# A change to a kernel

A Trainium2 kernel in raw Bass. Each change is traced through the code before it is run; then its result is given, and at the end why.

## The inputs

From the reference program:

~~~python
kernel_name = 'mk_decoder_postln_d1_seqx_r8_f45a67'
~~~

The reference program's inputs, by name, type and shape:

~~~text
x: float32 [64, 64, 128]
ctx_1024: float32 [64, 64, 128]
L0_attn_w_qc: float32 [128, 32]
L0_attn_w_qup: float32 [32, 512]
L0_attn_w_k: float32 [128, 64]
L0_attn_w_v: float32 [128, 64]
L0_attn_g_qnorm: float32 [64]
L0_attn_g_knorm: float32 [64]
L0_attn_w_gate: float32 [64, 3]
L0_attn_b_gate: float32 [3]
L0_attn_sink_logit: float32 [8]
L0_attn_w_out_group: float32 [2, 256, 64]
L0_attn_w_out: float32 [128, 128]
L0_xattn_Wq: float32 [128, 128]
L0_xattn_bq: float32 [128]
L0_xattn_Wk: float32 [128, 128]
L0_xattn_bk: float32 [128]
L0_xattn_Wv: float32 [128, 128]
L0_xattn_bv: float32 [128]
L0_xattn_Wo: float32 [128, 128]
L0_xattn_bo: float32 [128]
L0_ffn_norm_scale: float32 [128]
L0_ffn_gate_w: float32 [128, 8]
L0_ffn_gate_b: float32 [8]
L0_ffn_mlp1_w: float32 [8, 128, 512]
L0_ffn_mlp1_b: float32 [8, 512]
L0_ffn_mlp2_w: float32 [8, 256, 128]
L0_ffn_mlp2_b: float32 [8, 128]
~~~

## The kernel

This version passes the check below. Parts that the changes do not touch are left out, as marked.

~~~python
import math
import numpy as np
import concourse.bass as bass
from concourse import mybir
from concourse.alu_op_type import AluOpType as ALU
from contextlib import ExitStack
F32 = mybir.dt.float32
BF16 = mybir.dt.bfloat16
F32R = mybir.dt.float32r
U32 = mybir.dt.uint32
I32 = mybir.dt.int32
HIGH = 0xFFFFF000
ACT = mybir.ActivationFunctionType
AX = mybir.AxisListType
P = 128
T = 64
NEG = -1.0e30
CAP = 4096
TRASH = 2 * CAP
ONE, PLACE, WEIGHT, ROW = P, P + 1, P + 2, P + 3
# ... lines 21 to 23 left out
GATED = P + 8
# ... lines 25 to 32 left out
        self.eng, self.sem, self.n, self.shift = eng, sem, 0, None
# ... lines 34 to 41 left out
class Tile:
    def __init__(self, at, lag):
        i, u, unroll, tiles = at
        self.i, self.c, self.unroll = i, u - lag, unroll
        self.static = isinstance(i, int)
        self.t = i * unroll + self.c
        self.live = not self.static or 0 <= self.t < tiles
        self.u2, self.u4 = self.c % 2, self.c % 4
    def wait(self, eng, sem, per=1):
        eng.wait_ge(sem, (self.t + 1) * per)
    def free(self, eng, sem, ahead, per=1):
        if not self.static or self.t >= ahead:
            eng.wait_ge(sem, (self.t + 1 - ahead) * per)
    def ring(self, sems, back=0):
        return sems[(self.c - back) % len(sems)]
    def wait_ring(self, eng, sems, per, back=0):
        if not self.static or self.t >= back:
            n = len(sems)
            eng.wait_ge(self.ring(sems, back), (self.i * (self.unroll // n) + (self.c - back) // n + 1) * per)
def both(eng, own, cross, offset, tiles):
    at = lambda s: (s // 4, s % 4, 4, tiles)
# ... lines 63 to 72 left out
    at = lambda s: (s // 4, s % 4, 4, tiles)
# ... lines 74 to 91 left out
TABLES = {"table": 2 * 64 + 2 * 64 + 1 + 3 + 3 + 8 + 32 + 32 + 4 * 69 + P, "table64": 512 + 2 * P, "table32": P + 512}
# ... lines 93 to 95 left out
def attention(nc, ctx, ps, x, xT, table, table64, table32, v_dram, x1, tiles, later, disp):
    H, D, W = 8, 64, 69
    GW = 4 * W
    def sb(name, shape, dt=F32):
        return ctx.enter_context(nc.sbuf_tensor("a_" + name, shape, dt))
# ... lines 101 to 107 stand in the diff
    tb, KB, kd, qT, VB = columns(later.high, 9 * 32, 4 * W, 4 * D, 8 * P, 8 * P)
# ... lines 109 to 115 stand in the diff
    ta, tb = (v.rearrange("p (h d) -> p h d", h=9) for v in (ta, tb))
    KB = KB.rearrange("p (b q w) -> p b q w", b=2, q=2)
    kd = kd.rearrange("p (b h d) -> p b h d", b=2, h=2)
    qT = qT.rearrange("p (b c n) -> p b c n", b=2, c=4)
    VB = VB.rearrange("p (b q n) -> p b q n", b=4, q=2)
    E = later.weights.rearrange("p (b h d) -> p b h d", b=4, h=H)
    wqkv = tab[:, 0:640]
    gq, gk, gqc, wgate, bg, snk, cos, sin, maskf, idf = columns(
        tab[:, 640:], D, D, 1, 3, 3, H, 32, 32, GW, P)
    wogT, wout = (v.rearrange("p (g f) -> p g f", g=2) for v in columns(tab64[:, :], 512, 2 * P))
    wqcT, wqup = columns(tab32[:, :], P, H * D)
    gg = sb("gg", [P, 2, D])
# ... lines 128 to 133 left out
    s5 = sb("s5", [P, 2, H, 5])
    gl = sb("gl", [P, H, 3])
    nbg = sb("nbg", [P, 3])
    nb = sb("nb", [P, 2, H])
    u3 = sb("u3", [P, H, 3])
    mc = sb("mc", [P, H])
    arg = sb("arg", [P, 2, H, 7])
    ex = sb("ex", [P, 2, H, 7])
    den = sb("den", [P, 2, H, 3])
    dg = sb("dg", [P, H, 3])
    rdg = sb("rdg", [P, H, 3])
    dd = sb("dd", [P, H, 3])
    gs = sb("gs", [P, H])
    wt = sb("wt", [P, H, 3])
    pa = sb("pa", [P, 2, H])
    pc = sb("pc", [P, 2, H, 2])
# ... lines 150 to 155 left out
    ps_qk = flat[:, 0:9 * D].rearrange("p (h d) -> p h d", d=D)
    ps_qkv = flat[:, 0:10 * D].rearrange("p (h d) -> p h d", d=D)
    ps_y = ps[:, 1, 256:256 + P]
    ps_qT, ps_kT = ps[:, 2, :], ps[:, 3, 0:P]
    ps_S = ps[:, 4:6, 0:GW]
    ps_Sh = ps_S.rearrange("p a (h w) -> p a h w", w=W)
    ps_mx = ps[:, 4, 320:320 + H]
    ps_PT, ps_mT = ps[:, 6, :], ps[:, 7, :]
# ... lines 164 to 171 stand in the diff
    turned, qT_copied, kT_copied, k_means = sem("turned"), sem("qT_copied"), sem("kT_copied"), sem("k_means")
    scored, maxed, exped, args, small_exp = sem("scored"), sem("maxed"), sem("exped"), sem("args"), sem("small_exp")
    mixing, mixed, P_turned, PT_copied = sem("mixing"), sem("mixed"), sem("P_turned"), sem("PT_copied")
    summed, mT_copied, y_done, y_added = sem("summed"), sem("mT_copied"), sem("y_done"), sem("y_added")
# ... lines 176 to 182 left out
    def sync(sp):
        sp.dma_start(tab32[:, :], table32).then_inc(factors_in, 16)
        loads = [(tab[:, 512:], table), (tab64[:, :], table64)]
# ... lines 186 to 188 left out
        def load(t):
            if t >= 4:
                sp.wait_ge(projected, t - 3)
            sp.dma_start(xTt[:, t % 4, :], xT[:, t * P:t * P + P]).then_inc(xT_in[t % 4], 16)
        load(0)
        load(1)
        def slot(at):
# ... lines 196 to 201 stand in the diff
                    sp.wait_ge(later.cleared, 9)
                dst, src = later.loads[n]
                sp.dma_start(dst, src).then_inc(later.loaded, 16)
            if a.live and 6 <= a.t < 6 + later.FILLS:
# ... lines 206 to 212 left out
            b = Tile(at, 1)
            if b.live:
                b.wait(sp, kqv_copied)
                sp.dma_start(v_dram[bass.ds(b.t * P, P), :], qk[:, b.u4, 9, :]).then_inc(b.ring(v_kept), 16)
            e = Tile(at, 5)
            if e.live:
                e.wait_ring(sp, v_kept, 16)
                e.free(sp, summed, 4)
                for h in range(2):
# ... lines 222 to 231 stand in the diff
                sp.dma_start(x1[bass.ds(g.t * P, P), :], xo[:, g.u2, :]).then_inc(g.ring(stored), 16)
        return slot
    def tensor(pe):
        pe.wait_ge(factors_in, 16)
# ... lines 236 to 238 left out
        def output_product():
            for c in range(4):
                g, f = c // 2, (c % 2) * P
                last = nc.tensor.matmul(ps_mT[:, c * P:(c + 1) * P], wogT[:, g, f:f + P], wout[:, g, :],
                                        start=True, stop=True)
            last.then_inc(prods, 1)
        def slot(at):
            a, d, e, h, k = (Tile(at, n) for n in (0, 3, 4, 7, 8))
            if h.live:
                h.wait(pe, mixed)
                h.free(pe, PT_copied, 1)
                for c in range(4):
                    last = nc.tensor.transpose(
                        ps_PT[:, c * P:(c + 1) * P],
                        Pm[:, h.u2, 2 * c:2 * c + 2, :].rearrange("p h d -> p (h d)"), idf[:, :])
                last.then_inc(P_turned, 1)
            if e.live:
# ... lines 256 to 259 left out
                e.free(pe, exped, 1)
                for j in range(2):
                    nc.tensor.matmul(ps_S[:, j, :], idb[:, :], maskb[:, :], start=True, stop=False,
                                     skip_group_check=True)
                for c in range(4):
                    for g in range(2):
                        for q in range(2):
                            last = nc.tensor.matmul(
                                ps_Sh[D * q:D * q + D, g, c, :],
                                qT[D * g:D * g + D, e.u2, c, D * q:D * q + D],
                                KB[D * g:D * g + D, e.u2, q, :],
                                start=False, stop=True, skip_group_check=True)
                last.then_inc(scored, 1)
            if d.live:
# ... lines 274 to 277 left out
                for c in range(4):
                    nc.tensor.transpose(ps_qT[:, c * P:(c + 1) * P],
                                        qk[:, d.u4, 2 * c:2 * c + 2, :].rearrange("p h d -> p (h d)"), idf[:, :])
                nc.tensor.transpose(ps_kT, kd[:, d.u2, :, :].rearrange("p h d -> p (h d)"),
                                    idf[:, :]).then_inc(turned, 1)
            if k.live:
                k.wait(pe, mT_copied)
                k.free(pe, y_added, 1)
                before = Tile(at, 1)
                if before.live:
                    before.wait(pe, squared)
                for c in range(4):
                    last = nc.tensor.matmul(ps_y, mT[:, c, :], wc[:, c, :], start=(c == 0), stop=(c == 3))
                last.then_inc(y_done, 1)
            if a.live:
                a.wait_ring(pe, xT_in, 16)
                a.free(pe, squared, 1)
                if k.live:
                    k.wait(pe, y_added)
                nc.tensor.matmul(flat[:, 0:512], xTt[:, a.u4, :], wqkv[:, 0:512], start=True, stop=True)
# ... lines 298 to 301 left out
            if h.live:
# ... lines 303 to 305 left out
                h.wait_ring(pe, v_spread, 32)
                h.free(pe, mT_copied, 1)
                for q in range(2):
                    last = nc.tensor.matmul(
                        ps_mT.rearrange("p (c t) -> p c t", c=4)[:, :, D * q:D * q + D],
                        VB[:, h.u4, q, :], PT[:, :, D * q:D * q + D], start=True, stop=True)
                last.then_inc(summed, 1)
        return slot
    def scalar(act):
        act.wait_ge(prods, 1)
        nc.scalar.activation(wqkv[:, 0:512], ps_qT, ACT.Copy).then_inc(weights_kept, 1)
        def slot(at):
# ... lines 318 to 328 left out
            if e.live:
# ... lines 330 to 332 left out
                for g in range(H):
                    last = nc.scalar.activation(E[:, e.u4, g, :], ps_Sh[:, g % 2, g // 2, 0:D], ACT.Exp,
                                                bias=nb[:, e.u2, g:g + 1], scale=rinv[:, e.u4, g:g + 1],
                                                accum_out=den[:, e.u2, g, 1:2])
                last.then_inc(exped, 1)
            if a.live:
                a.wait(act, projected)
                a.free(act, turned, 4)
                a.wait_ring(act, v_kept, 16, back=4)
                nc.scalar.activation(qk[:, a.u4, :, :], ps_qkv, ACT.Copy).then_inc(kqv_copied, 1)
                a.free(act, mean_sq, 2)
                nc.scalar.activation(sq[:, a.u2, :, 0:D], ps_qk, ACT.Square,
                                     scale=D ** -0.5).then_inc(squared, 1)
# ... lines 346 to 359 left out
    def gpsimd(pool):
        n = Count(pool, pool_n)
        G = nc.gpsimd
# ... lines 363 to 375 left out
        for g in range(2):
            G.memset(later.VB[T * g:T * g + T, :, :, :, 16 + g:17 + g], 1.0).then_inc(later.cleared, 1)
# ... lines 378 to 381 left out
        def slot(at):
            b, e, f, k = (Tile(at, n) for n in (1, 4, 6, 8))
            if f.live:
# ... lines 385 to 391 left out
                G.tensor_tensor(
                    Pv, Pv, pc[:, f.u2, :, :].rearrange("p h n -> p (h n)").unsqueeze(2)
                    .to_broadcast([P, 2 * H, 32]), ALU.add).then_inc(mixed, 1)
            if b.live:
                b.wait(pool, kqv_copied)
                b.free(pool, roped, 1)
                q = qk[:, b.u4, 0:9, :]
                G.tensor_tensor(tb[:, :, :].rearrange("p h (w k) -> p h w k", w=2),
                                q[:, :, 0:32].rearrange("p h (w k) -> p h w k", w=2)[:, :, ::-1, :],
                                sin[:, :].rearrange("p (w k) -> p w k", w=2).unsqueeze(1).to_broadcast([P, 9, 2, 16]),
                                ALU.mult).then_inc(sined, 1)
            if e.live:
# ... lines 404 to 406 left out
                c = n.add(G.tensor_tensor(gl[:, :, :], s5[:, e.u2, :, 2:5],
                                          rinv[:, e.u4, 0:H].unsqueeze(2).to_broadcast([P, H, 3]), ALU.mult))
                n.upto(c)
                G.tensor_tensor(arg[:, e.u2, :, 4:7], nbg[:, :].unsqueeze(1).to_broadcast([P, H, 3]),
# ... lines 411 to 415 left out
            if b.live:
                b.wait(pool, mean_sq)
                b.free(pool, exped, 4)
                b.free(pool, x1_done, 11)
                w = 10 if k.live else 9
                G.tensor_tensor(rinv[:, b.u4, 0:w], ms[:, b.u2, 0:w], halfneg[:, 0:w],
                                ALU.pow).then_inc(inv_rms, 1)
        return slot
    def vector(dve):
        n = Count(dve, dve_n)
        V = nc.vector
        n.add(V.memset(VB[:, :, :, :], 0.0))
        n.add(V.memset(sq[:, :, :, D:D + 1], 1e-6))
# ... lines 429 to 432 left out
        for h in range(2):
            n.add(V.scalar_tensor_tensor(gg[:, h, :], gq[:, :], D ** -0.5, gk[:, :], ALU.mult, ALU.mult))
        n.add(V.tensor_scalar(wg[:, :], wgate[:, :], gqc[:, 0:1], None, ALU.mult))
        n.settle()
        n.add(V.tensor_copy(KB[:, :, :, 66:69].rearrange("p b q w -> p (b q) w"),
                            wg[:, :].unsqueeze(1).to_broadcast([P, 4, 3])))
        n.settle()
        dve.sem_inc(made, 1)
        def slot(at):
            b, c, d, e, f, k, l = (Tile(at, m) for m in (1, 2, 3, 4, 5, 8, 9))
            if e.live:
                e.wait(dve, scored)
                n_max = n.add(V.tensor_reduce(ps_mx.rearrange("p (h a) -> p a h", a=2),
                                              ps_Sh[:, :, :, 0:D], AX.X, ALU.max))
                e.free(dve, gate_args, 2)
                V.tensor_copy(s5[:, e.u2, :, :].rearrange("p (h a) w -> p a h w", a=2),
                              ps_Sh[:, :, :, D:W]).then_inc(scores_kept, 1)
                n.upto(n_max)
                e.wait(dve, inv_rms)
                e.free(dve, exped, 2)
                V.scalar_tensor_tensor(nb[:, e.u2, :], ps_mx, -1.0, rinv[:, e.u4, 0:H], ALU.mult,
                                       ALU.mult).then_inc(maxed, 1)
            if k.live:
# ... lines 456 to 462 stand in the diff
                V.tensor_reduce(ms[:, b.u2, 0:9], sq[:, b.u2, :, :], AX.X, ALU.add).then_inc(mean_sq, 1)
            if k.live:
                k.wait(dve, y_added)
                n_bn = n.add(V.bn_stats(st[:, :], r[:, k.u2, :]))
# ... lines 467 to 469 left out
            if d.live:
                d.wait(dve, turned)
                d.free(dve, scored, 2)
                V.tensor_copy(KB[:, d.u2, :, 0:D],
                              ps_kT.rearrange("p (b k) -> p b k", b=2)).then_inc(kT_copied, 1)
                d.wait(dve, kT_copied)
                V.tensor_reduce(KB[:, d.u2, :, 64:66],
                                KB[:, d.u2, :, 0:D].rearrange("p b (n k) -> p b n k", n=2),
# ... lines 478 to 486 left out
            if l.live:
                inv_std, done, count = rstd(l.t)
                dve.wait_ge(done, count)
                l.wait_ring(dve, stored, 16, back=2)
                V.tensor_scalar(xo[:, l.u2, :], r[:, l.u2, :], mv[:, l.u2, 0:1], inv_std,
                                ALU.subtract, ALU.mult).then_inc(x1_done, 1)
            if e.live:
                e.wait(dve, scores_kept)
                n_un = n.add(V.scalar_tensor_tensor(
                    u3[:, :, 0:2], s5[:, e.u2, :, 0:2], 1.0 / 32,
                    rinv[:, e.u4, 0:H].unsqueeze(2).to_broadcast([P, H, 2]), ALU.mult, ALU.mult))
            if b.live:
                b.wait(dve, kqv_copied)
                b.free(dve, roped, 1)
                q = qk[:, b.u4, 0:9, :]
                n_ta = n.add(V.tensor_tensor(ta[:, :, :], q[:, :, 0:32],
                                             cos[:, :].unsqueeze(1).to_broadcast([P, 9, 32]), ALU.mult))
# ... lines 504 to 509 left out
            if c.live:
# ... lines 511 to 513 left out
                V.scalar_tensor_tensor(kd[:, c.u2, :, :], qk[:, c.u4, 8:9, :].to_broadcast([P, 2, D]),
                                       rinv[:, c.u4, 8:9], gg[:, :, :], ALU.mult,
                                       ALU.mult).then_inc(k_normed, 1)
            if e.live:
                n.upto(n_mc)
                n_arg = n.add(V.tensor_tensor(arg[:, e.u2, :, 0:3], u3[:, :, :],
                                              mc[:, :].unsqueeze(2).to_broadcast([P, H, 3]), ALU.subtract))
# ... lines 521 to 527 left out
            if f.live:
# ... lines 529 to 539 left out
                n.add(V.scalar_tensor_tensor(dd[:, :, :], gs[:, :].unsqueeze(2).to_broadcast([P, H, 3]), 1e-6,
# ... lines 541 to 546 left out
                V.scalar_tensor_tensor(pc[:, f.u2, :, :], ex[:, f.u2, :, 0:2], 1.0 / 32,
                                       wt[:, :, 0:1].to_broadcast([P, H, 2]),
                                       ALU.mult, ALU.mult).then_inc(mixing, 1)
        return slot
    return sync, tensor, scalar, gpsimd, vector, stored
class Later:
    FILL = 16
# ... lines 554 to 560 stand in the diff
            return ctx.enter_context(nc.sbuf_tensor("l_" + name, shape, dt))
        def sem(name):
            return ctx.enter_context(nc.semaphore("l_" + name))
# ... lines 564 to 570 stand in the diff
        self.VB = sb("VB", [P, 4, 2, 8, 32])
        keys, weights = sb("keys", [P, 3072]), sb("weights", [P, 2048])
        shifted = sb("shifted", [P, 16 * P])
        self.keys, self.weights, self.shifted = keys[:, :], weights[:, :], shifted[:, :]
        self.R = sb("R", [P, 32, 2, ROW])
        words = self.R[:, :, :, :].rearrange("p t k d -> p (t k d)")
        self.blank = self.pattern = words[:, 0:self.FILL * ROW]
        self.free_rows = words[:, self.FILL * ROW:]
# ... lines 579 to 581 left out
        self.W1h = sb("W1h", [P, E, 2 * I], F32R)
        self.W1l = sb("W1l", [P, E, 2 * I], F32R)
        self.W1 = self.W1l[:, :, :].bitcast(F32)
        self.high = self.W1h[:, :, :].bitcast(F32).rearrange("p e n -> p (e n)")
        self.W2 = w2.rearrange("p (e j n) -> p e j n", e=E, j=2)
# ... lines 587 to 591 left out
        self.sel = sb("sel", [72, E, P], BF16)
# ... lines 593 to 599 left out
        self.entries = sb("entries", [1, 2, 2, self.NB], I32)
# ... lines 601 to 603 left out
        part = -(-self.WIDTH // 4)
        self.loads = [(self.bo_raw[r:r + 1, :], ap["bo"].rearrange("(a d) -> a d", a=1)) for r in (0, 32, 64)]
        self.loads += [(self.table[:, c:min(c + part, self.WIDTH)], ap["later_table"][:, c:min(c + part, self.WIDTH)]) for c in range(0, self.WIDTH, part)]
        self.loads += [(self.W1[:, e:e + 2, :], ap["w1"][:, e:e + 2, :]) for e in range(0, E, 2)]
        self.loads += [(self.W0[i], ap["w1_first"][:, 4 * i:4 * i + 4, :]) for i in range(2)]
        self.all_loaded = 16 * len(self.loads)
def cross_attention(nc, ctx, ps, x1, x1_stored, ctxT, biases, disp, tiles, later):
    H, D, T = 16, 8, 64
# ... lines 612 to 628 left out
    def sem(name):
        return ctx.enter_context(nc.semaphore("x_" + name))
    wq, wk, wv, wo, idf, hm = later.wq, later.wk, later.wv, later.wo, later.idf, later.hm
# ... lines 632 to 659 left out
    NB = later.NB
    past, wm = sb("past", [1, NB, 8]), sb("wm", [1, NB, 8])
    wr, er, first_row = sb("wr", [P, 8]), sb("er", [1, 2, NB]), sb("first_row", [1, NB])
    wv2 = wv.rearrange("p (c g d) -> p c g d", g=2, d=D)
    xa = sb("xa", [P, 4, P])
    ct = sb("ct", [P, 8, P])
# ... lines 666 to 672 stand in the diff
    PT = sb("PT", [P, 8, P])
    rz = sb("rz", [P, H])
    o_ = sb("o", [P, 2, P])
    oT = sb("oT", [P, 2, P])
    xb = sb("xb", [P, 4, GATED])
    r = sb("r", [P, 2, GATED])
# ... lines 679 to 681 left out
    ps_x, ps_oT, ps_y = ps[:, 0, 0:P], ps[:, 0, P:2 * P], ps[:, 0, 2 * P:2 * P + GATED]
    ps_q, ps_k = ps[:, 2, 0:P], ps[:, 2, P:2 * P]
    ps_v = ps[:, 2, 2 * P:3 * P].rearrange("p (b f) -> p b f", b=2)
    ps_S = ps[:, 3:5, :].rearrange("p a (h k) -> p (a h) k", k=T)
# ... lines 686 to 690 left out
        sem(k) for k in ("bo_made", "prepared", "W0_scaled", "W1_less", "W1_cut", "B_part", "B_rest"))
# ... lines 692 to 694 left out
    k_spread = sem("k_spread")
    row_ready, gate_sums, lg_kept = (sem(k) for k in ("row_ready", "gate_sums", "lg_kept"))
    gap, gap_exp, chosen, counted, ranked, rank_read, placed = (
        sem(k) for k in ("gap", "gap_exp", "chosen", "counted", "ranked", "rank_read", "placed"))
    table_made, tallied, tally_read = later.table_made, sem("tallied"), sem("tally_read")
    x_turned, x1T_ready, projected, q_ready, k_ready, v_projected, v_ready = (
        sem(n) for n in ("x_turned", "x1T_ready", "projected", "q_ready", "k_ready", "v_projected", "v_ready"))
    scored, shifted, exped = sem("scored"), sem("shifted"), sem("exped")
    P_turned, PT_ready, summed, normed = sem("P_turned"), sem("PT_ready"), sem("summed"), sem("normed")
    o_turned, oT_ready, y_done, y_added = (sem(n) for n in ("o_turned", "oT_ready", "y_done", "y_added"))
    ln_var, ln_rstd = sem("ln_var"), sem("ln_rstd")
    dve_n = sem("dve_n")
    scattered = later.scattered
    def W0(e):
        return later.W0[e // 4][:, e % 4, :]
# ... lines 710 to 713 left out
    def send_row(pool, row):
# ... lines 715 to 720 left out
        nc.gpsimd.indirect_dma_start(
            out=disp[:, :], out_offset=bass.IndirectOffsetOnAxis(ap=pos[:, B, k_, j:j + 1], axis=0),
# ... lines 723 to 730 left out
    later.bank_read = bank_read
    def sync(sp):
        def slot(at):
            a, h = (Tile(at, n) for n in (0, 9))
            if a.live:
                a.wait_ring(sp, x1_stored, 16)
                a.free(sp, x_turned, 4)
                sp.dma_start(xa[:, a.u4, :], x1[a.t * P:a.t * P + P, :]).then_inc(xa_in[a.u4], 16)
                a.free(sp, v_projected, 8)
                sp.dma_start(ct[:, a.t % 8, :], ctxT[:, a.t * P:a.t * P + P]).then_inc(ct_in[a.u4], 16)
# ... lines 741 to 743 left out
            if h.live:
                h.free(sp, y_added, 4)
                sp.dma_start(xb[:, h.u4, 0:P], x1[h.t * P:h.t * P + P, :]).then_inc(h.ring(xb_in), 16)
        return slot, lambda: None
# ... lines 748 to 753 stand in the diff
                if k.t == 0:
                    pe.wait_ge(bo_made, 3)
                    pe.wait_ge(prepared, 3)
                k.wait(pe, oT_ready)
                k.free(pe, y_added, 1)
                before = Tile(at, 1)
                if before.live:
                    before.wait(pe, x1T_ready)
                nc.tensor.matmul(ps_y[:, 0:P], later.onesb[0:72, :], bo[:, :], start=True, stop=False,
                                 skip_group_check=True)
                nc.tensor.matmul(ps_y[:, P:GATED], x1T[:, k.t % 12, :], gw[:, :], start=False, stop=False,
# ... lines 765 to 770 stand in the diff
                for c in range(8):
                    last = nc.tensor.transpose(ps_PT[:, c, :],
# ... lines 773 to 790 stand in the diff
            if h.live:
                h.wait(pe, normed)
                h.free(pe, oT_ready, 1)
            if k.live:
# ... lines 795 to 800 stand in the diff
                b.wait(pe, x1T_ready)
                pe.wait_ge(*fourth(ct_in, b.t))
                b.free(pe, q_ready, 1)
                b.free(pe, k_ready, 1)
            if w.live:
                w.free(pe, v_ready, 1)
                for q in range(2):
                    for g in range(2):
                        last = nc.tensor.matmul(ps_v[T * g:T * g + T, q, :], ct[:, w.t % 8, T * q:T * q + T],
                                                wv2[:, :, g, :], start=True, stop=True)
                last.then_inc(v_projected, 1)
            if b.live:
                before = Tile(at, 5)
# ... lines 814 to 825 left out
            before = Tile(at, 8)
# ... lines 827 to 832 left out
            if z.t in last_of:
# ... lines 834 to 841 left out
                last = nc.tensor.matmul(ps_rank[:, 0:size, :], ones32[:, :],
                                        cum[:, B + part_of(B), :].unsqueeze(1).to_broadcast([P, size, 8]), start=False,
                                        stop=False, skip_group_check=True)
                for i in range(size - 1):
                    last = nc.tensor.matmul(ps_rank[:, i + 1:size, :], later.onesb[:, :],
                                            ohs[:, B % 2, i, :].unsqueeze(1).to_broadcast([P, size - 1 - i, 8]),
                                            start=False, stop=(i == size - 2), skip_group_check=True)
                last.then_inc(ranked, 1)
# ... lines 850 to 854 left out
            if f.live:
                f.wait(pe, PT_ready)
                f.wait(pe, v_ready)
                for c in range(8):
                    for q in range(2):
                        last = nc.tensor.matmul(ps_O[T * q:T * q + T, c, :], PT[:, c, T * q:T * q + T],
                                                VB[:, f.u4, q, c, :], start=True, stop=True)
                last.then_inc(summed, 1)
# ... lines 863 to 868 left out
    def scalar(act):
        def slot(at):
# ... lines 871 to 876 left out
            if e.live:
                e.wait(act, shifted)
                e.free(act, P_turned, 2)
                nc.scalar.activation(E[:, e.u2, :, :], sh[:, e.u2, :, :], ACT.Exp,
                                     scale=D ** -0.5).then_inc(exped, 1)
# ... lines 882 to 895 left out
            if b.live:
                b.wait(act, projected)
                b.free(act, scored, 6)
                b.free(act, k_spread, 4)
                nc.scalar.activation(kT[:, b.u4, :], ps_k, ACT.Identity, bias=bkc[:, :]).then_inc(k_ready, 1)
                nc.scalar.activation(qT[:, b.t % 6, :], ps_q, ACT.Identity, bias=bqc[:, :]).then_inc(q_ready, 1)
            if v.live:
                v.wait(act, v_projected)
                v.free(act, summed, 4)
                for g in range(2):
                    s = slice(T * g, T * g + T)
                    last = nc.scalar.activation(
                        VB[s, v.u4, :, :, D * g:D * g + D],
                        ps_v[s, :, :].rearrange("p b (c d) -> p b c d", d=D),
                        ACT.Copy)
                last.then_inc(v_ready, 1)
# ... lines 912 to 926 left out
            if w.t == 21:
                nc.scalar.activation(later.sel[:, :, :], later.pick[0:72, :].unsqueeze(2).to_broadcast([72, 8, P]),
# ... lines 929 to 935 left out
    def gpsimd(pool):
        G = nc.gpsimd
        pool.wait_ge(later.loaded, later.all_loaded)
        pool.wait_ge(later.filled, later.all_filled)
        def slot(at):
            c, k, w = (Tile(at, n) for n in (3, 10, 4))
# ... lines 942 to 947 left out
                G.tensor_tensor(later.rs[:, k.t, :], ve[:, k.u2, :], later.halfneg[:, 0:2],
                                ALU.pow).then_inc(ln_rstd, 1)
            if c.live:
                c.wait(pool, k_ready)
# ... lines 952 to 959 stand in the diff
                pool.wait_ge(W1_cut, e + 1)
                G.tensor_tensor(later.W1l[:, e, :], later.W1[:, e, :], W1c[:, e % 2, :],
                                ALU.subtract).then_inc(later.W1_low, 1)
            for row in scatter_at[step_of(at)]:
                send_row(pool, row)
        return slot, lambda: None
    def vector(dve):
        n = later.count = Count(dve, dve_n)
        mark = [0]
        V = nc.vector
        dve.wait_ge(later.loaded, later.all_loaded)
        dve.wait_ge(later.filled, later.all_filled)
        def slot(at):
            d, g, k, l, w, v, z, y = (Tile(at, m) for m in (5, 8, 10, 11, 1, 2, 12, 16))
# ... lines 974 to 981 left out
            bc = lambda ap: ap[:, 0:size].unsqueeze(2).to_broadcast([P, size, 8])
            if phase >= 0:
                rb = later.rt[:, :].unsqueeze(1).to_broadcast([P, size, 8])
# ... lines 985 to 993 left out
            if rank:
# ... lines 995 to 997 left out
                V.tensor_tensor(Rk[:, 0:ysize, :], ps_rank[:, 0:ysize, :],
                                later.eoff[part_of(yB)].unsqueeze(1).to_broadcast([P, ysize, 8]),
                                ALU.add).then_inc(rank_read, 1)
            if g.live:
                n.upto(n_rz)
                g.free(dve, o_turned, 2)
                V.tensor_tensor(o_[:, g.u2, :].rearrange("p (h d) -> p h d", d=D).rearrange("p (c h) d -> p c h d", h=2),
                                ps_O[:, :, 0:16].rearrange("p c (h d) -> p c h d", d=D),
                                rz[:, :].rearrange("p (c h) -> p c h", h=2).unsqueeze(3).to_broadcast([P, 8, 2, D]),
                                ALU.mult).then_inc(normed, 1)
            if k.live:
# ... lines 1009 to 1011 left out
                V.tensor_tensor(r[:, k.u2, :], ps_y, xb[:, k.u4, :], ALU.add).then_inc(y_added, 1)
            if d.live:
                d.wait(dve, scored)
                n_mx = n.add(V.tensor_reduce(mx[:, :], ps_S, AX.X, ALU.max))
            if k.live:
                k.wait(dve, y_added)
# ... lines 1018 to 1034 left out
            if d.live:
                n.upto(n_mx)
                d.free(dve, exped, 2)
                V.tensor_tensor(sh[:, d.u2, :, :], ps_S, mx[:, :].unsqueeze(2).to_broadcast([P, H, T]),
                                ALU.subtract).then_inc(shifted, 1)
# ... lines 1040 to 1117 left out
            if w.t == 8:
# ... lines 1119 to 1121 left out
                V.tensor_copy(wo[:, P:GATED], ps_gates[:, 0:8]).then_inc(prepared, 1)
# ... lines 1123 to 1158 left out
        def table(part, phase_):
# ... lines 1160 to 1189 left out
        later.double = double
        return slot, lambda: None
    return sync, tensor, scalar, gpsimd, vector, late, send_row
def experts(nc, ctx, ps, disp, Y, out, tiles, later, late, send_row):
    E, I = 8, 256
    NB, G, Q = 16, 4, 72
# ... lines 1196 to 1202 left out
    def sem(name):
        return ctx.enter_context(nc.semaphore("m_" + name))
# ... lines 1205 to 1228 left out
    ps_y = ps[:, 7, 0:2 * P].rearrange("p (j n) -> p j n", j=2)
    blk_in, kept = ([sem(f"{k}{i}") for i in range(4)] for k in ("blk_in", "kept"))
    t_turned, t_cut, t_high, t_low, up, gated, multiplied, h_ready, h_turned, hT_ready, down = (
        sem(k) for k in ("t_turned", "t_cut", "t_high", "t_low", "up", "gated", "multiplied", "h_ready",
                         "h_turned", "hT_ready", "down"))
    y_ready = later.y_ready
    rows_in = [sem(f"rows_in{i}") for i in range(groups)]
    stored = [sem(f"stored{i}") for i in range(2)]
    doubled, totalled, ln_var, ln_rstd, shifted, out_done = (
        sem(k) for k in ("doubled", "totalled", "ln_var", "ln_rstd", "shifted", "out_done"))
# ... lines 1239 to 1243 left out
        at = b - 2 * PA * part_of(p)
# ... lines 1245 to 1256 left out
    def sync(sp):
        def store(g):
            sp.wait_ge(out_done, g + 1)
            sp.dma_start(out[G * P * g:G * P * (g + 1), :].rearrange("(t p) d -> p t d", p=P),
                         xo[:, g % 2, :, :]).then_inc(stored[g % 2], 16)
# ... lines 1262 to 1268 left out
        for p in range(PAIRS):
# ... lines 1270 to 1275 left out
            for j in range(2):
                b = 2 * p + j
                sp.dma_start(blk[:, b % NB, :], disp[bass.ds(rows[b], P), :]).then_inc(blk_in[p % 4], 16)
# ... lines 1279 to 1298 left out
        for k in range(2):
            sp.wait_ge(stored[k], 16 * ((groups + 1 - k) // 2))
    def tensor(pe):
# ... lines 1302 to 1306 left out
        def turn_rows(p):
# ... lines 1308 to 1310 left out
            for j in range(2):
                last = nc.tensor.transpose(ps_t[:, p % 2, j, :], blk[:, (2 * p + j) % NB, 1:ONE + 1], idf[:, :])
            last.then_inc(t_turned, 1)
# ... lines 1314 to 1317 left out
        def pair(s):
            p, q, u = s, s - 2, s - 1
            if p < PAIRS:
# ... lines 1321 to 1324 left out
                for j in range(2):
                    e = expert[2 * p + j]
                    tops = [(th[:, p % 2, j, :], W1h), (th[:, p % 2, j, :], W1l), (tl[:, p % 2, j, :], W1h)]
                    for i, (left, right) in enumerate(tops):
                        for half, dst in ((0, ps_g), (1, ps_l)):
                            last = nc.tensor.matmul(
# ... lines 1331 to 1333 left out
                last.then_inc(up, 1)
# ... lines 1335 to 1345 left out
            if q >= 0:
                pe.wait_ge(hT_ready, q + 1)
                for j in range(2):
                    for c in range(2):
                        last = nc.tensor.matmul(
# ... lines 1351 to 1353 left out
                last.then_inc(down, 1)
            if 0 <= u < PAIRS:
# ... lines 1356 to 1358 left out
                for j in range(2):
                    for c in range(2):
                        last = nc.tensor.transpose(ps_h[:, 2 * j + c, :], h[:, u % 2, j, c * P:(c + 1) * P], idf[:, :])
                last.then_inc(h_turned, 1)
# ... lines 1363 to 1376 left out
    def scalar(act):
        def finish(t):
            g = t // G
            if t % G == 0:
                act.wait_ge(shifted, g + 1)
                if g >= 2:
                    act.wait_ge(stored[g % 2], 16 * (g // 2))
            src = Ya[:, t, :] if g < early else total(g)[:, t % G * P:(t % G + 1) * P]
            last = nc.scalar.activation(xo[:, g % 2, t % G, :], src, ACT.Identity,
                                        bias=nmr[:, g % 2, t % G:t % G + 1], scale=rs[:, g % 2, t % G:t % G + 1])
            if t % G == G - 1:
                last.then_inc(out_done, 1)
# ... lines 1389 to 1396 left out
        def pair(s):
# ... lines 1398 to 1404 left out
            if q >= 0:
# ... lines 1406 to 1408 left out
                for j in range(2):
                    b = 2 * q + j
                    last = nc.scalar.activation(y[:, q % 4, j, :], ps_y[:, j, :], ACT.Copy,
                                                scale=blk[:, b % NB, WEIGHT:WEIGHT + 1])
                last.then_inc(y_ready, 1)
# ... lines 1414 to 1471 left out
    def vector(dve):
        n = later.count
        V = nc.vector
# ... lines 1475 to 1485 left out
        def shift(g):
# ... lines 1487 to 1489 left out
            V.scalar_tensor_tensor(nmr[:, g % 2, :], mv[:, g % 2, :, 0], -1.0, rs[:, g % 2, :], ALU.mult,
                                   ALU.mult).then_inc(shifted, 1)
# ... lines 1492 to 1504 left out
        def variance(g):
            n.upto(mark[g])
            if g >= 2:
                dve.wait_ge(shifted, g - 1)
# ... lines 1509 to 1551 left out
def build(nc, ap, out):
    rows = ap["x"].shape[0]
    tiles = rows // P
# ... lines 1555 to 1557 left out
    v_dram, x1 = scratch("v_dram", (rows, T)), scratch("x1_dram", (rows, P))
    disp = scratch("disp_dram", (DISP, ROW))
    Y = scratch("y_dram", (TRASH, P))
    with ExitStack() as ctx:
        later = Later(nc, ctx, ap)
        ps = ctx.enter_context(nc.psum_tensor("ps", [P, 8, 512], F32))
        own = attention(nc, ctx, ps, *(ap[k] for k in ("x", "xT", "table", "table64", "table32")), v_dram, x1, tiles, later,
# ... lines 1565 to 1585 left out
def rope_tables():
    half = 16
    inv = (np.float32(1.0) / np.float32(10000.0) ** (np.arange(half, dtype=np.float32) * np.float32(2.0) / np.float32(32))).astype(np.float32)
    ang = np.arange(T, dtype=np.float32)[:, None] * inv[None, :]
    c, s = np.cos(ang).astype(np.float32), np.sin(ang).astype(np.float32)
    return np.tile(np.concatenate([c, c], 1), (2, 1)), np.tile(np.concatenate([-s, s], 1), (2, 1))
def mask_table():
    q = np.arange(P)[:, None] % T
    k = np.arange(T)[None, :]
    keys = np.where(k <= q, 0.0, NEG)
    blocks = np.where((np.arange(2)[None, :] + 1) * 32 - 1 <= q, 0.0, NEG)
# ... lines 1597 to 1603 stand in the diff
def rank_table():
    return np.broadcast_to(8.0 - np.arange(8), (P, 8)).astype(np.float32)
_OUT = (64, 64, 128)
def kernel(**inputs):
    import concourse.bacc as bacc
    from concourse.bass_utils import run_bass_kernel_spmd
    g = {k: np.asarray(v) for k, v in inputs.items()}
    x = g["x"].reshape(-1, P)
    a, xa, f = (lambda k, p=p: g["L0_" + p + k] for p in ("attn_", "xattn_", "ffn_"))
    rows = lambda v: np.broadcast_to(v, (P, v.shape[-1]))
    twice = lambda v: np.concatenate([v, v], 0)
    cos, sin = rope_tables()
    ident = np.eye(P, dtype=np.float32)
    one = np.float32(1.0)
    w1 = f("mlp1_w").reshape(8, P, 256, 2).transpose(1, 0, 3, 2).reshape(P, 8, 512)
    arrays = {
        "x": x, "xT": x.T, "ctxT": g["ctx_1024"].reshape(-1, P).T,
        "table": np.concatenate([
            a("w_k"), a("w_v"), rows(a("g_qnorm")), rows(a("g_knorm")), twice(a("g_qnorm")[:, None]), twice(a("w_gate")),
            rows(a("b_gate")), rows(a("sink_logit")), cos, sin, mask_table(), ident], 1),
        "table64": np.concatenate([
            *a("w_out_group").transpose(0, 2, 1), *a("w_out").reshape(2, T, P)], 1),
        "table32": np.concatenate([a("w_qc").T, a("w_qup")], 1),
        "later_table": np.concatenate([
            ident, xa("Wq"), xa("Wk"), xa("Wv"), xa("Wo"), np.zeros((P, 8), np.float32), head_mask_table(), xa("bo")[:, None], xa("bq")[:, None], xa("bk")[:, None],
            xa("bv")[:, None], f("norm_scale")[:, None], np.append(f("norm_scale")[1:], one)[:, None],
            np.append(np.broadcast_to(f("norm_scale")[0], P - 1), -one)[:, None], f("gate_w"), rows(f("gate_b")), rank_table(),
            *(rows(np.float32(at) + n * P * np.arange(8, dtype=np.float32)) for at, (t, n) in zip(LISTS, PARTS)), expert_rows(),
            rows(np.arange(2 * max(PART_PAIRS), dtype=np.float32)), np.triu(np.ones((P, P), np.float32), 1),
            rows(np.array([1.0, 1.0 + 1e-5], np.float32)), rows(np.array([1e-5, 1e-10], np.float32)),
            f("mlp2_w").reshape(8, 2, P, P).transpose(2, 0, 1, 3).reshape(P, -1)], 1),
        "bo": xa("bo"), "w1": np.concatenate([w1[1:], f("mlp1_b").reshape(8, 256, 2).transpose(0, 2, 1).reshape(1, 8, 512)]),
        "w1_first": np.concatenate([np.broadcast_to(w1[0:1], (P - 1, 8, 512)),
                                    np.broadcast_to(np.repeat(np.array([0, 1], np.float32), 256), (1, 8, 512))]),
        "b": f("mlp2_b"),
    }
    arrays = {k: np.ascontiguousarray(v) for k, v in arrays.items()}
# ... lines 1641 to 1647 left out
~~~

## The check

Each version is built for the chip and then run in the instruction-level simulator with its race detector on. The run must end, and the outputs must be finite and agree with the reference within bounds. A version can fail by a data race, a semaphore race, a deadlock, NaN or inf, wrong values, a read of memory that it has not written, or a refusal by the build. The simulator fills memory that was never written with NaN and refuses most reads of bytes that still belong to an earlier tile.

## Change 1, to the kernel above

~~~diff
--- before.py
+++ after.py
@@ -101,7 +101,7 @@
     def sem(name):
         return ctx.enter_context(nc.semaphore("a_" + name))
     tab, tab64, tab32, Pm, mT, wc, PT, xt, r = columns(
-        later.free_rows, 512 + TABLES["table"], TABLES["table64"], TABLES["table32"], 2 * H * D, 4 * P, 4 * P, 4 * P, 2 * P,
+        later.free_rows, 512 + TABLES["table"], TABLES["table64"], TABLES["table32"], 2 * H * D, 4 * P, 4 * P, 4 * P, 4 * P,
         2 * P)
     tab64, tab32 = tab64[0:D, :], tab32[0:32, :]
     qk, ta = columns(later.keys, 40 * D, 9 * 32)
@@ -109,7 +109,7 @@
     sq, xTt = columns(later.shifted, 18 * (D + 1), 4 * P)
     Pm = Pm.rearrange("p (b h d) -> p b h d", b=2, h=H)
     mT, wc, PT = (v.rearrange("p (c n) -> p c n", c=4) for v in (mT, wc, PT))
-    xt, r = (v.rearrange("p (b n) -> p b n", b=2) for v in (xt, r))
+    xt, r = xt.rearrange("p (b n) -> p b n", b=4), r.rearrange("p (b n) -> p b n", b=2)
     xTt = xTt.rearrange("p (b n) -> p b n", b=4)
     qk = qk.rearrange("p (b h d) -> p b h d", b=4, h=10)
     sq = sq.rearrange("p (b h d) -> p b h d", b=2, h=9)
@@ -164,8 +164,8 @@
     loaded, factors_in = sem("loaded"), sem("factors_in")
     made = sem("made")
     prods, weights_kept = sem("prods"), sem("weights_kept")
-    x_in, stored = ([sem(f"{k}{i}") for i in range(2)] for k in ("x_in", "stored"))
-    xT_in, v_spread, v_kept = ([sem(f"{k}{i}") for i in range(4)] for k in ("xT_in", "v_spread", "v_kept"))
+    stored = [sem(f"stored{i}") for i in range(2)]
+    x_in, xT_in, v_spread, v_kept = ([sem(f"{k}{i}") for i in range(4)] for k in ("x_in", "xT_in", "v_spread", "v_kept"))
     sined, scores_kept, gate_args = sem("sined"), sem("scores_kept"), sem("gate_args")
     projected, kqv_copied, squared = sem("projected"), sem("kqv_copied"), sem("squared")
     roped, mean_sq, inv_rms, k_normed = sem("roped"), sem("mean_sq"), sem("inv_rms"), sem("k_normed")
@@ -196,6 +196,10 @@
             a = Tile(at, 0)
             if a.t + 2 < tiles:
                 load(a.t + 2)
+            f = Tile(at, 5)
+            if f.live:
+                f.free(sp, y_added, 4)
+                sp.dma_start(xt[:, f.u4, :], x[bass.ds(f.t * P, P), :]).then_inc(f.ring(x_in), 16)
             n = a.t - 18
             if a.live and 0 <= n < len(later.loads):
                 if n == 0:
@@ -222,10 +226,6 @@
                     sp.dma_start(VB[D * h:D * h + D, e.u4, :, D * h:D * h + D],
                                  v_dram[e.t * P:e.t * P + P, :].rearrange("(q k) d -> k q d", q=2)
                                  ).then_inc(e.ring(v_spread), 16)
-            f = Tile(at, 7)
-            if f.live:
-                f.free(sp, y_added, 2)
-                sp.dma_start(xt[:, f.u2, :], x[bass.ds(f.t * P, P), :]).then_inc(f.ring(x_in), 16)
             g = Tile(at, 10)
             if g.live:
                 g.wait(sp, x1_done)
@@ -456,7 +456,7 @@
                 k.wait(dve, y_done)
                 k.wait_ring(dve, x_in, 16)
                 k.free(dve, x1_done, 2)
-                V.tensor_tensor(r[:, k.u2, :], ps_y, xt[:, k.u2, :], ALU.add).then_inc(y_added, 1)
+                V.tensor_tensor(r[:, k.u2, :], ps_y, xt[:, k.u4, :], ALU.add).then_inc(y_added, 1)
             if b.live:
                 b.wait(dve, squared)
                 b.free(dve, inv_rms, 2)
@@ -554,7 +554,7 @@
     NB = 2 * max(PART_PAIRS)
     FILLS = 8 * CAP // (P * FILL)
     CHUNK = P * FILL
-    WIDTH = 5 * P + 8 + 8 + 1 + 6 + 6 * 8 + NB + P + 4 + 8 * 2 * P
+    WIDTH = 5 * P + 8 + 4 + 1 + 6 + 6 * 8 + NB + P + 4 + 8 * 2 * P
     def __init__(self, nc, ctx, ap):
         E, I = 8, 256
         def sb(name, shape, dt=F32):
@@ -564,7 +564,7 @@
         self.table = sb("table", [P, self.WIDTH])
         (self.idf, self.wq, self.wk, self.wv, self.wo, self.hm, self.bo_col, self.bqc, self.bkc, self.bvc, self.ns, self.ns_next, self.first, self.gw, self.gb,
          self.rt, eoff0, eoff1, self.pick, self.blocks, self.upper, self.vscale, self.voff, w2) = columns(
-             self.table[:, :], P, P, P, P, GATED, 8, 1, 1, 1, 1, 1, 1, 1, E, E, E, E, E, E, self.NB, P, 2, 2, E * 2 * P)
+             self.table[:, :], P, P, P, P, GATED, 4, 1, 1, 1, 1, 1, 1, 1, E, E, E, E, E, E, self.NB, P, 2, 2, E * 2 * P)
         self.eoff = (eoff0, eoff1)
         self.bo_raw, self.bo = sb("bo_raw", [72, P]), sb("bo", [72, P], BF16)
         self.Braw = sb("Braw", [72, P])
@@ -666,7 +666,7 @@
     x1T = sb("x1T", [P, 12, P])
     kT = sb("kT", [P, 4, P])
     qT = sb("qT", [P, 6, P])
-    KB = later.keys.rearrange("p (b q c k) -> p b q c k", b=3, q=2, c=8)
+    KB = later.keys[:, 0:3 * 8 * T].rearrange("p (b q c k) -> p b q c k", b=3, q=2, c=4)
     mx = sb("mx", [P, H])
     sh = later.shifted[:, 0:2 * H * T].rearrange("p (b h k) -> p b h k", b=2, h=H)
     E = later.weights.rearrange("p (b h k) -> p b h k", b=2, h=H)
@@ -748,6 +748,16 @@
     def tensor(pe):
         pe.wait_ge(later.loaded, later.all_loaded)
         pe.wait_ge(later.cleared, 9)
+        def scores(d, half):
+            for a in range(2):
+                r = 2 * a + half
+                s = slice(32 * r, 32 * r + 32)
+                for q in range(2):
+                    last = nc.tensor.matmul(
+                        ps_S[T * q:T * q + T, 4 * r:4 * r + 4, :].rearrange("p h k -> p (h k)"),
+                        qT[s, d.t % 6, T * q:T * q + T],
+                        KB[s, d.t % 3, q, :, :].rearrange("p h k -> p (h k)"), start=True, stop=True)
+            return last
         def slot(at):
             a, b, w, d, f, h, k, z = (Tile(at, n) for n in (0, 1, 4, 5, 7, 9, 10, 15))
             if k.live:
@@ -765,6 +775,11 @@
                                  skip_group_check=True)
                 nc.tensor.matmul(ps_y, oT[:, k.u2, :], wo[:, :], start=False, stop=True,
                                  skip_group_check=True).then_inc(y_done, 1)
+            if d.live:
+                d.wait(pe, q_ready)
+                d.wait(pe, k_spread)
+                d.free(pe, shifted, 1)
+                scores(d, 0)
             if f.live:
                 f.wait(pe, exped)
                 f.free(pe, PT_ready, 1)
@@ -773,18 +788,8 @@
                                                E[:, f.u2, 2 * c:2 * c + 2, :].rearrange("p h k -> p (h k)"),
                                                idf[:, :])
                 last.then_inc(P_turned, 1)
-            if d.live:
-                d.wait(pe, q_ready)
-                d.wait(pe, k_spread)
-                d.free(pe, shifted, 1)
-                for g in range(2):
-                    s = slice(T * g, T * g + T)
-                    for q in range(2):
-                        last = nc.tensor.matmul(
-                            ps_S[T * q:T * q + T, 8 * g:8 * g + 8, :].rearrange("p h k -> p (h k)"),
-                            qT[s, d.t % 6, T * q:T * q + T],
-                            KB[s, d.t % 3, q, :, :].rearrange("p h k -> p (h k)"), start=True, stop=True)
-                last.then_inc(scored, 1)
+                if d.live:
+                    scores(d, 1).then_inc(scored, 1)
             if a.live:
                 pe.wait_ge(*fourth(xa_in, a.t))
                 a.free(pe, x1T_ready, 1)
@@ -795,6 +800,8 @@
                 k.wait(pe, y_added)
             if a.live:
                 nc.tensor.transpose(ps_x, xa[:, a.u4, :], idf[:, :]).then_inc(x_turned, 1)
+            if d.live and not f.live:
+                scores(d, 1).then_inc(scored, 1)
             if h.live:
                 nc.tensor.transpose(ps_oT, o_[:, h.u2, :], idf[:, :]).then_inc(o_turned, 1)
             if b.live:
@@ -952,8 +959,8 @@
                 c.free(pool, scored, 3)
                 G.tensor_tensor(
                     KB[:, c.t % 3, :, :, :],
-                    kT[:, c.u4, :].rearrange("p (b k) -> p b k", b=2).unsqueeze(2).to_broadcast([P, 2, 8, T]),
-                    hm[:, :].unsqueeze(1).unsqueeze(3).to_broadcast([P, 2, 8, T]),
+                    kT[:, c.u4, :].rearrange("p (b k) -> p b k", b=2).unsqueeze(2).to_broadcast([P, 2, 4, T]),
+                    hm[:, :].unsqueeze(1).unsqueeze(3).to_broadcast([P, 2, 4, T]),
                     ALU.mult).then_inc(k_spread, 1)
             if w.t in weights_at:
                 e = weights_at[w.t]
@@ -1597,7 +1604,7 @@
     one = np.concatenate([keys, blocks, np.zeros((P, 3))], 1)
     return np.tile(one, (1, 4)).astype(np.float32)
 def head_mask_table():
-    return (np.arange(P)[:, None] // 8 % 8 == np.arange(8)[None, :]).astype(np.float32)
+    return (np.arange(P)[:, None] // 8 % 4 == np.arange(4)[None, :]).astype(np.float32)
 def expert_rows():
     p = np.arange(P)[:, None]
     return ((p % 32 == np.arange(8)[None, :]) & (p < 96)).astype(np.float32)
~~~

### Trace

1. The hunks, in order.
- Column sizes: `xt` grows from 2*P to 4*P inside `later.free_rows`, and `r` moves up by 256 words.
- The view of `xt` becomes `b=4`; `r` keeps `b=2`.
- Semaphores: `stored` stays two, `x_in` becomes four.
- SP: the `xt` load moves from lag 7 at the slot's end to lag 5 near its start, with `free(sp, y_added, 4)`, `u4` and `ring(x_in)`. The old block goes.
- Vector: the residual add reads `xt[:, k.u4, :]`.
- `WIDTH` and the `hm` column go from 8 to 4.
- `KB` becomes `b=3, q=2, c=4` over 1536 words.
- PE of cross attention: a helper `scores(d, half)` with 32-row operands replaces the 64-row loop. Half 0 runs before the P transposes, half 1 after them, or after `ps_x` when `f` is not live.
- Pool: the spread of K has 4 heads instead of 8.
- `head_mask_table` becomes [P, 4].

2. Space in `free_rows`. ROW = 131, so `R` has 32*2*131 = 8384 words, of which 16*131 = 2096 are `blank`; 6288 remain. `TABLES["table"]` is 128+128+1+3+3+8+32+32+276+128 = 739. The columns are 1251+768+640+1024+512+512+512+512+256 = 5987. It fits with 301 words to spare. The SBUF tensor itself does not grow.

3. Does cross attention write `R` rows over `r` or `xt` too early? Row t of `R` starts at 262*(t-8) in `free_rows`, so `r` (5731 to 5987) meets rows 29 and 30; formerly it met rows 28 and 29. Row 8 already lies on `tab`, which is needed until the last own tile. The 13 `later.loads` go one a slot from slot 18, so they end at slot 30, and cross attention waits for all of them. Rows 29 and 30 are likely written only after own tile 31's add at slot 39. The shift moves `r` to later rows, which is the harmless direction. The `R` writers are left out.

4. The `xt` ring. `t = i * unroll + c`, so with unroll 4, `u4` is t%4 for any lag, and `wait_ring` waits on sem t%4 for (t//4+1)*16.
- Tile 0: loaded in slot 5 without a wait, on x_in[0], which reaches 16. Vector at slot 8 waits for 16 and reads slot 0.
- Tile 4: SP in slot 9 waits y_added >= 1, so tile 0's read is complete. x_in[0] goes to 32, and tile 4 waits for 32.
- Tile 31: x_in[3] to 128, wait 128, after y_added >= 28.
Could two DMAs on one x_in be in flight? `f.free(sp, y_added, 4)` forbids that, since y_added for t-4 itself followed the wait on that DMA. The wait that left with the old block (y_added, 2 back) protected a two-slot ring that no longer exists.

5. Can SP block at the new place? In slot s it waits y_added >= (s-5)+1-4 = s-8, the same value as formerly at lag 7, (s-7)+1-2. Tile s-9's add belongs to vector slot s-1. That needs x_in of s-9 (issued at slot s-4), x1_done two back, and y_done. Behind y_done on PE at slot s-1 are `squared` of tile s-2, and earlier in the queue v_spread for tiles up to s-9; xT for tile s-1 was issued at slot s-3. ACT's `a.wait_ring(act, v_kept, 16, back=4)` at slot s-1 needs tile s-5, stored at slot s-4. None of these is issued by SP after the new wait in slot s, so there is no cycle.

6. The table. 4*P + GATED = 5*P+8; then 4; then seven ones; six times E = 8; NB; P; 2+2; 8*2*P. That is the new `WIDTH`. The host concatenates the mask at [P,4] in the same place. Four table loads remain since `part` is a ceiling quarter. Other uses of `hm` and `KB`, if any, stand in left-out lines.

7. The arithmetic of scores. `head_mask_table` is 1 where p//8 % 4 == j. On rows 32r to 32r+31, column j keeps only rows 32r+8j to 32r+8j+7, which is head 4r+j. The output is `ps_S[..., 4 * r:4 * r + 4, :]`. Half 0 gives r = 0 and 2, half 1 gives r = 1 and 3, so all 16 heads are produced by both calls. For r=3, q=1: partitions 64..127, heads 12..15, query columns 64..127, keys of batch 1. Correct.

8. Shapes and operands. 3*2*4*64 = 1536 words, slice `0:3 * 8 * T` = 1536. Pool's operands are all [P,2,4,64] in SBUF. Each matmul has K=32, M=64, N=256, with `qT` and `KB` both starting at 32r: 0, 32, 64, 96. The Trainium skill (TensorE page) allows tile positions at 0/32/64/96, matching the operands' start partitions, and outputs start at 0 or 64. A builder restriction on 96 is not visible.

9. PSUM: do two row tiles meet in one bank? `ps_S` is banks 3 and 4. The PSUM page says that writes from different row tiles into one bank × quadrant collide. In half 0, row tile 0 writes bank 3 and row tile 64 bank 4; in half 1, row tile 32 writes bank 3 and row tile 96 bank 4. So concurrent tiles go to different banks within a half.
Between the halves, when `f` is live, stand eight transposes of 128 rows using the whole array. For d.t = 0 and 1 (cross slots 5 and 6) `f.t` is -2 and -1; `a` is live there, so `nc.tensor.transpose(ps_x, xa[:, a.u4, :], idf[:, :])` stands between. Matmuls start and end in program order, so a full-array operation separates the row groups.

10. Do the two `start=True` matmuls in bank 3 hurt each other? `start` clears bits, not data, and each group is a single matmul with nothing to accumulate. r=0's data stays.

11. Sync around `ps_S`. Half 0 follows `d.free(pe, shifted, 1)`, so tile d-1's last vector read is complete. `scored` is incremented once a tile, on half 1's last matmul: through the `f.live` branch, or through `d.live and not f.live`, never both. PE order makes that increment cover half 0. For tile 31 `f` is live (tile 29), so the count reaches 32.

12. Deadlock on PE: the P transposes of tile d-2 now come after the wait for `shifted` of d-1. That shift needs `exped` of d-3, whose `P_turned` need is two further back, from earlier slots. Half 1 still waits on `exped` of d-2 and PT_ready, and those came before the old scores as well. For the first two tiles the extra wait is on xa_in and x1T_ready, which do not need `scored`. Closed.

13. KB reuse: tile c overwrites slot c%3 after `c.free(pool, scored, 3)`, and that follows both halves of tile c-3. The new slots of 512 words lie inside the region formerly covered. Own `qk` under it is last read by PE at slot 34, before any cross KB write at offset+3.

14. Weighing. No fault was found. The riskiest new access is half 1's write to bank 3 from row tile 32 after half 0's from row tile 0; the transposes between close it. The residual doubt is the builder's view of operands at partition 96 and left-out uses of `hm`. The forecast is a pass.

Verdict before the run: it passes the check (chance of passing: 79 in 100).

### Result

The version failed with a data race.

~~~text
PsumBankConflict: PSUM bank conflict (core 0): PE WRITE(ps) and the earlier PE WRITE(ps) both use PSUM bank 3, partitions 0-31, and nothing orders them: the earlier instruction is PE instruction #1143 and engine PE is only synchronized with PE instructions through #1132. PSUM collision: two Tensor Engine matmuls from different row tiles (stationary operands at SBUF partitions 0 and 32, tiling mode 32x64) write the same PSUM bank quadrant (partitions 0-63 and 0-63) without ordering. The PE array runs different row tiles of one tiling mode concurrently; on trn2 this is NRT error 1004 (PSUM_COLLISION) at 4 or more fp32 columns per matmul and silently wrong sums at 1-2 columns.
Prior Instruction I-3090 :  PE Matmult wait:S[x_k_spread]>=1 out=[dt.float32@ps_set+1536:[[4096, 64], [1, 256]]] in=[dt.float32@l_keys_set:[[3072, 32], [1, 256]], dt.float32@x_qT_set:[[768, 32], [1, 64]]] start_tensor_calc=True stop_tensor_calc=True tile_size=(32, 64) tile_position=(0, 0) 
Current Instruction I-3097 :  PE Matmult out=[dt.float32@ps_set+1792:[[4096, 64], [1, 256]]] in=[dt.float32@l_keys_set+98304:[[3072, 32], [1, 256]], dt.float32@x_qT_set+24576:[[768, 32], [1, 64]]] start_tensor_calc=True stop_tensor_calc=True tile_size=(32, 64) tile_position=(32, 0) 
~~~

## Trying a fix

The message names two score matmuls of cross tile 0. The earlier, #1143 with `x_k_spread>=1`, is r=0, q=0 of `scores(d, 0)`: row tile 0, output at 1536, bank 3. The current one is r=1, q=0 of `scores(d, 1)`: row tile 32, output 1536+4*64=1792, same bank and partitions. PE is synchronized only through #1132. The change's split into 32-row tiles set this off; the old 64-row tiles had a bank each. Here only the `ps_x` transpose stands between the halves, later the `ps_PT` transposes, and queue order is no wait. PE must therefore wait on a completion following half 0. `x_turned` and `P_turned` already give one in the two branches, without a new semaphore. Banks 3 and 4 carry both pairs, so both branches need it; successive tiles are ordered through `shifted`.

~~~diff
--- before.py
+++ after.py
@@ -790,4 +790,5 @@
                 last.then_inc(P_turned, 1)
                 if d.live:
+                    f.wait(pe, P_turned)
                     scores(d, 1).then_inc(scored, 1)
             if a.live:
@@ -802,4 +803,5 @@
                 nc.tensor.transpose(ps_x, xa[:, a.u4, :], idf[:, :]).then_inc(x_turned, 1)
             if d.live and not f.live:
+                a.wait(pe, x_turned)
                 scores(d, 1).then_inc(scored, 1)
             if h.live:
~~~

Each wait counts a transpose issued after half 0, and PE completes matmuls in order, so both halves become ordered. Tiles 0 and 1 wait for `x_turned` 6 and 7; later tiles wait for `P_turned` at `f.t+1`. Every counted increment precedes its wait in the PE queue, so no deadlock arises, and later increments follow the wait. The remaining risk is a second fault in left-out uses of `hm` or in the `R` rows, since the run stopped at cross tile 0. Chance of passing: 85 in 100.

The patched version passed the check.

The check confirms that a wait on `x_turned` or `P_turned` orders the two halves; the patched version was not run on a chip. The patch cures the fault. It orders slightly more than the two score halves need: half 1 also waits for the `ps_x` or `ps_PT` transposes. The change stays whole. Neither wait was tested alone.

## Why change 1 failed

The rule that decides the case is in the Trainium skill (PSUM page): different row tiles must not access one PSUM bank at the same time, and software must synchronize them. Before the change each row tile of the scores had its own bank, and `d.free(pe, shifted, 1)` ordered one tile's scores behind the last. A full-array transpose lies between the halves, and the simulator run does not show whether a chip would collide in spite of it.

The trace in hindsight. Step 9 went wrong. It identified the exact pair, "row tile 32 writes bank 3" after row tile 0, then closed it with "Matmuls start and end in program order, so a full-array operation separates the row groups". That took program order for a wait: ordered starts and ends do not make the first write end before the second starts. The TensorE page does say that MATMULs start and end in program order, but it also describes tiles overlapping with starts about 4 ns apart. In the failing version no printed line between `scores(d, 0)` and `scores(d, 1)` waits on half 0: the only increment on a score matmul is `scored`, on half 1. That was visible before the run.

Step 14 repeats the error by naming the transposes as what closes the risk. They do serve in the patched version, but through a wait on their completion counts, not by their place in the queue. Step 11's "PE order makes that increment cover half 0" concerns the reader of `scored` and does not order the two writes.

To carry over. When a matmul is split into more row tiles, list the PSUM bank and quadrant of each row tile's output; if two row tiles of one tiling mode share one, look for a semaphore wait or an explicit drain that covers the first before the second, and do not accept PE queue order alone, or intervening transposes without a wait on their completion or a drain.
